# A change to a kernel

A Trainium2 kernel in raw Bass. Each change is traced through the code before it is run; then its result is given, and at the end why.

## The inputs

From the reference program:

~~~python
kernel_name = 'mk_gnn_ffn_d4_gnn_r32_64c004'
~~~

The reference program's inputs, by name, type and shape:

~~~text
x: float32 [3125, 256]
src: int32 [50000]
dst: int32 [50000]
edge_attr_4: float32 [50000, 4]
edge_attr_8: float32 [50000, 8]
L0_gnn_W: float32 [256, 256]
L0_gnn_a: float32 [512]
L0_ffn_router_w: float32 [32, 256]
L0_ffn_router_b: float32 [32]
L0_ffn_W1: float32 [32, 256, 64]
L0_ffn_b1: float32 [32, 64]
L0_ffn_W2: float32 [32, 64, 256]
L0_ffn_b2: float32 [32, 256]
L1_gnn_w1_s: float32 [64, 64]
L1_gnn_w1_v: float32 [64, 64]
L1_gnn_wsc_s: float32 [64, 64]
L1_gnn_wsc_v: float32 [64, 64]
L1_gnn_w2_s: float32 [128, 64]
L1_gnn_w2_v: float32 [128, 64]
L1_gnn_fc_w1: float32 [8, 64]
L1_gnn_fc_w2: float32 [64, 64]
L1_gnn_fc_w3: float32 [64, 256]
L1_gnn_g_s: float32 [64]
L1_gnn_g_v: float32 [64]
L1_ffn_router_w1: float32 [256, 128]
L1_ffn_router_b1: float32 [128]
L1_ffn_router_w2: float32 [128, 6]
L1_ffn_router_b2: float32 [6]
L1_ffn_expert_w1: float32 [6, 256, 256]
L1_ffn_expert_b1: float32 [6, 256]
L1_ffn_expert_w2: float32 [6, 256, 256]
L1_ffn_expert_b2: float32 [6, 256]
L1_ffn_expert_w3: float32 [6, 256, 256]
L1_ffn_expert_b3: float32 [6, 256]
L2_gnn_Wq: float32 [256, 256]
L2_gnn_bq: float32 [256]
L2_gnn_Wk: float32 [256, 256]
L2_gnn_bk: float32 [256]
L2_gnn_Wv: float32 [256, 256]
L2_gnn_bv: float32 [256]
L2_gnn_Wo: float32 [256, 256]
L2_gnn_bo: float32 [256]
L2_gnn_W1: float32 [256, 512]
L2_gnn_b1: float32 [512]
L2_gnn_W2: float32 [512, 256]
L2_gnn_b2: float32 [256]
L2_gnn_g1: float32 [256]
L2_gnn_be1: float32 [256]
L2_gnn_g2: float32 [256]
L2_gnn_be2: float32 [256]
L2_ffn_Wr: float32 [256, 8]
L2_ffn_br: float32 [8]
L2_ffn_W1: float32 [8, 256, 256]
L2_ffn_b1: float32 [8, 256]
L2_ffn_g1: float32 [8, 256]
L2_ffn_be1: float32 [8, 256]
L2_ffn_m1: float32 [8, 256]
L2_ffn_v1: float32 [8, 256]
L2_ffn_W2: float32 [8, 256, 256]
L2_ffn_b2: float32 [8, 256]
L2_ffn_g2: float32 [8, 256]
L2_ffn_be2: float32 [8, 256]
L2_ffn_m2: float32 [8, 256]
L2_ffn_v2: float32 [8, 256]
L2_ffn_Wo: float32 [8, 256, 256]
L2_ffn_bo: float32 [8, 256]
L3_gnn_W: float32 [4, 256, 64]
L3_gnn_att: float32 [4, 128]
L3_ffn_router_w: float32 [8, 256]
L3_ffn_w1: float32 [8, 256, 256]
L3_ffn_b1: float32 [8, 256]
L3_ffn_w2: float32 [8, 256, 256]
L3_ffn_b2: float32 [8, 256]
~~~

## The kernel

This version passes the check below. Parts that the changes do not touch are left out, as marked.

~~~python
from collections import namedtuple
from contextlib import ExitStack
import concourse.bass as bass
from concourse import mybir
FP = mybir.dt.float32
BF = mybir.dt.bfloat16
F16 = mybir.dt.float16
I32 = mybir.dt.int32
U32 = mybir.dt.uint32
ALU = mybir.AluOpType
ACT = mybir.ActivationFunctionType
AX = mybir.AxisListType
# ... lines 13 to 15 left out
NT = 25
# ... lines 17 to 33 left out
        self.sem, self.base, self.n, self.step = sem, base, n, step
    def at(self, i):
        return self.sem, self.base + (i + 1) * self.step
# ... lines 37 to 41 left out
        self.marks = marks
    def sem(self, i):
        return self.marks[i % len(self.marks)].sem
    def at(self, i):
        return self.marks[i % len(self.marks)].at(i // len(self.marks))
# ... lines 47 to 51 left out
        self.sem, self.n = sem, 0
    def up(self):
        self.n += 1
        return self.sem
    def now(self):
        return self.sem, self.n
def due(i, lag, n):
    return [i - lag] if 0 <= i - lag < n else []
def build(nc, A, out, stop=8):
    ctx = ExitStack()
    with ctx:
# ... lines 63 to 67 left out
        def marks(name, n, step=1):
            if name not in counted:
                counted[name] = [ctx.enter_context(nc.semaphore(name)), 0]
            m = Marks(counted[name][0], counted[name][1], n, step)
            counted[name][1] += n * step
            return m
        def ring(name, buffers, n, transfers=1, first=0):
            return Ring([marks(f"{name}{first + b}", len(range(b, n, buffers)), 16 * transfers) for b in range(buffers)])
        P, V, S, Q = [Own(ctx.enter_context(nc.semaphore(f"own_{n}"))) for n in ("pe", "dve", "act", "pool")]
        X = sb("X", [128, NT, D])
# ... lines 78 to 89 left out
        mv = sb("mv", [128, NT, 2])
        eps = sb("eps", [128, 3])
        TAF = sb("TAF", [128, NH])
        rstd = sb("rstd", [128, NT])
# ... lines 94 to 127 left out
        PB = [ctx.enter_context(nc.psum_tensor(f"PB{i}", [128, 512], FP)) for i in range(8)]
# ... lines 129 to 150 left out
        made = marks("made", 1)
# ... lines 152 to 154 left out
        def setup():
            ici = XNT[:, 1, NP_ - NC:NP_].bitcast(I32)
            def pool(e):
# ... lines 158 to 168 left out
                e.iota(ici, pattern=[[1, NC]], base=0, channel_multiplier=0).then_inc(made.sem, 1)
                e.wait_ge(*consts.last)
            def dve(e):
                e.memset(ones[:, :], 1.0)
                e.memset(onesb[:, :], 1.0)
                e.memset(eps[:, 0:1], 1e-5)
                e.memset(eps[:, 1:2], 1e-3)
                e.memset(eps[:, 2:3], NOBODY)
                e.memset(X[:, NT - 1, :], 0.0)
                e.wait_ge(*made.last)
# ... lines 179 to 193 left out
        def rank(T, n, E, table, ntt, bits, pos=None, scratch=None):
# ... lines 195 to 202 left out
            W = region([128, n])
# ... lines 204 to 297 left out
        late = {}
        def tile_stats(e, t):
            if t == 0:
                late["layer"] = late.get("layer", -1) + 1
            head = late.get(("head", late["layer"]))
            e.bn_stats(out=stats[:, t, :], in_=X[:, t, :]).then_inc(V.up(), 1)
            bn[t] = V.now()
            if t:
                e.wait_ge(*bn[t - 1])
                m = e.bn_aggr(out=mv[:, t - 1, :], in_=stats[:, t - 1, :])
                if head and t % 5 == 0:
                    m.then_inc(head.norm.moments.sem, 1)
                else:
                    m.then_inc(V.up(), 1)
            if head and t >= head.LAG:
                head.dve_normal(e, t - head.LAG)
        class Norm:
            def __init__(self, parts=1):
                self.moments = marks("moments", parts)
                self.deviations = marks("deviations", parts)
            def dve_last(self, e):
                e.wait_ge(*bn[NT - 1])
                e.bn_aggr(out=mv[:, NT - 1, :], in_=stats[:, NT - 1, :]).then_inc(self.moments.sem, 1)
                self.dve_rstd(e)
            def dve_rstd(self, e):
                e.wait_ge(*self.deviations.last)
                e.reciprocal(rstd[:, :], rstd[:, :]).then_inc(V.up(), 1)
                e.wait_ge(*V.now())
            def act(self, e, scale=1.0):
                e.wait_ge(*self.moments.last)
                e.activation(rstd[:, :], mv[:, :, 1], ACT.Sqrt, bias=eps[:, 0:1], scale=scale).then_inc(self.deviations.sem, 1)
            def act_part(self, e, t):
                if t == 0 or (t % 5 == 3 and t < NT - 5):
                    h = -(-t // 5)
                    of = slice(5 * h, 5 * h + 5)
                    e.wait_ge(*self.moments.at(h))
                    e.activation(rstd[:, of], mv[:, of, 1], ACT.Sqrt, bias=eps[:, 0:1], scale=1.0).then_inc(
                        self.deviations.sem, 1)
            def act_all(self, e, src, waste):
                e.wait_ge(*x_in.last)
                for t in range(NT):
                    m = e.activation(waste[:, t, :], src[:, t, :], ACT.Copy, scale=1.0 / D, accum_out=mv[:, t, 0:1])
                m.then_inc(S.up(), 1)
                e.wait_ge(*S.now())
                for t in range(NT):
                    m = e.activation(waste[:, t, :], src[:, t, :], ACT.Square, bias=mv[:, t, 0:1], scale=-1.0,
                                     accum_out=mv[:, t, 1:2])
                m.then_inc(self.moments.sem, 1)
                self.act(e, 1.0 / D)
        def normal(e, dst, src, t):
            return e.tensor_scalar(dst, src[:, t, :], mv[:, t, 0:1], rstd[:, t:t + 1], ALU.subtract, ALU.mult)
        class Turns:
            def __init__(self, xn, nb, bank=0, names=("rows", "turned", "xnt")):
                self.xn, self.nb, self.bank = xn, nb, bank
                self.norm = None
# ... lines 353 to 370 left out
            def act(self, e, t):
                if self.norm:
                    self.norm.act_part(e, t)
                e.wait_ge(*self.turned.at(t))
                e.activation(XNT[:, :, t * 128:(t + 1) * 128],
                             PB[self.bank + t % 2][:, 0:256].rearrange("p (k n) -> p k n", k=2), ACT.Copy).then_inc(self.xnt.sem, 1)
            def act_affine(self, e, t, gc, bc):
                e.wait_ge(*self.turned.at(t))
                e.activation(XNT[:, 0, t * 128:(t + 1) * 128], PB[self.bank + t % 2][:, 0:128], ACT.Identity,
                             bias=bc[:, 0:1], scale=gc[:, 0:1])
                e.activation(XNT[:, 1, t * 128:(t + 1) * 128], PB[self.bank + t % 2][:, 128:256], ACT.Identity,
                             bias=bc[:, 1:2], scale=gc[:, 1:2]).then_inc(self.xnt.sem, 1)
        class Head:
            LAG = 7
            def __init__(self, layer, norm, turns):
                self.norm, self.turns = norm, turns
                turns.norm = norm
                late["head", layer] = self
            def dve_normal(self, e, t):
                if t % 5 == 0:
                    of = slice(t, t + 5)
                    e.wait_ge(*self.norm.deviations.at(t // 5))
                    e.reciprocal(rstd[:, of], rstd[:, of]).then_inc(V.up(), 1)
                    e.wait_ge(*V.now())
                normal(e, self.turns.xn[:, t, :], X, t).then_inc(self.turns.rows.sem, 1)
            def dve_last(self, e):
                e.wait_ge(*bn[NT - 1])
                e.bn_aggr(out=mv[:, NT - 1, :], in_=stats[:, NT - 1, :]).then_inc(self.norm.moments.sem, 1)
# ... lines 399 to 402 left out
        class Sort:
# ... lines 404 to 568 left out
            def act_move(self, e, c):
# ... lines 570 to 576 left out
                for k in range(2):
                    m = e.activation(self.L[:, c % self.RB, k, :], self.lanes[:, b % 2, j, :], ACT.Copy,
                                     scale=self.N2[:, c, k:k + 1])
# ... lines 580 to 602 left out
        class Fine:
            BLOCKS, ROWS, ROUNDS = 4, NC // 4, 16
            def __init__(self, turn_bank, back_bank):
# ... lines 606 to 613 left out
                self.taken = marks("selected", 1)
# ... lines 615 to 628 left out
            def dve_take(self, e):
                n, KT = self.ROWS, self.KT
                e.wait_ge(*self.turned.last)
                e.tensor_copy(KT[0:n].rearrange("p b l -> p (b l)"), PB[self.bank][0:n, :]).then_inc(self.taken.sem, 1)
                self.at = [self.taken.last] * self.BLOCKS
# ... lines 634 to 664 left out
        def l0_gnn():
            K, O = [region([128, EC], I32) for _ in range(2)]
# ... lines 667 to 686 left out
            mixed = marks("mixed", 1)
            wx = marks("wx", 1)
            norm = Norm()
# ... lines 690 to 763 left out
            def pe_project(e):
# ... lines 765 to 769 left out
                m.then_inc(mixed.sem, 1)
# ... lines 771 to 784 left out
            def act_project(e):
                norm.act_all(e, X, xflat.rearrange("p (t d) -> p t d", d=D))
                for i in range(NT + 2):
# ... lines 788 to 791 left out
                    for t in due(i, 2, NT):
# ... lines 793 to 796 left out
                        e.activation(hb[:, t % 4, 0:257], PB[2 + t % 2][:, 0:257], ACT.Copy).then_inc(h_kept.sem, 1)
            def dve_project(e):
                e.wait_ge(*mixed.last)
# ... lines 800 to 811 left out
            GB, OB, TB, EB = 6, 9, 3, 4
# ... lines 813 to 837 left out
            x_done = marks("x_done", NT)
# ... lines 839 to 923 left out
            def act_edges(e):
                e.wait_ge(*cleared.last)
                for i in range(SG + 10):
                    for g in due(i, 8, SG):
# ... lines 928 to 931 left out
                        for j in range(G):
                            m = e.activation(msg[:, g % 2, j, 0:258], Gt[:, g % GB, j, :], ACT.Copy,
                                             scale=ev[:, g % EB, j:j + 1])
                            if j % 2:
                                m.then_inc(weighed.sem, 1)
                    for g in due(i, 7, SG):
                        e.wait_ge(*leaked.at(g))
                        e.activation(ev[:, g % EB, :], lr[:, g % EB, :], ACT.Exp, scale=-1.0).then_inc(weight.sem, 1)
                    for g in due(i, 3, SG):
# ... lines 941 to 943 left out
                        e.activation(OHT[:, g % TB, :], PB[g % 2][:, :], ACT.Copy).then_inc(oht_kept.sem, 1)
                    act_dst(e, i)
                e.wait_ge(*rowsums.last)
                for t in range(NT):
                    e.activation(ACC[:, t, 0:256], ACC[:, t, 0:256], ACT.Relu, scale=rs[:, t:t + 1]).then_inc(scaled.sem, 1)
            def dve_edges(e):
# ... lines 950 to 981 left out
                e.reciprocal(rs, rs).then_inc(rowsums.sem, 1)
                for t in range(NT):
                    e.wait_ge(*scaled.at(t))
                    e.tensor_tensor(X[:, t, :], X[:, t, :], ACC[:, t, 0:256], ALU.add).then_inc(x_done.sem, 1)
                    e.wait_ge(*x_done.at(t))
# ... lines 987 to 1013 left out
        class LinearRouter:
# ... lines 1015 to 1024 left out
            def sp(self, e):
                e.dma_start(self.w, halves_of(self.weight)).then_inc(self.weights.sem, 16)
                if self.b is not None:
                    e.dma_start(self.b, self.bias.partition_broadcast(128)).then_inc(self.weights.sem, 16)
# ... lines 1029 to 1060 left out
        class HiddenRouter:
# ... lines 1062 to 1097 left out
            def act(self, e, turns):
                for i in range(NT + 4):
# ... lines 1100 to 1103 left out
                    for g in (g for g in range(7) if i == min(NT, 4 * g + 4) + 1):
                        n0, n1 = g * 512, min(NP_, (g + 1) * 512)
                        e.wait_ge(*self.hidden.at(g))
                        e.activation(self.rh[:, n0:n1], PB[2 + g % 2][:, 0:n1 - n0], ACT.Relu,
                                     bias=self.b1).then_inc(self.hidden_kept.sem, 1)
# ... lines 1109 to 1114 left out
        class Softmax:
# ... lines 1116 to 1121 left out
            def dve(self, e, lgt):
# ... lines 1123 to 1129 left out
                e.reciprocal(mx, mx).then_inc(V.up(), 1)
# ... lines 1131 to 1155 left out
        class TwoBySoftmax:
# ... lines 1157 to 1161 left out
            def dve(self, e, lgt, top, ix, rw):
# ... lines 1163 to 1169 left out
                e.reciprocal(rw[:, 0, :], d).then_inc(V.up(), 1)
# ... lines 1171 to 1177 left out
        class TwoByShare:
# ... lines 1179 to 1181 left out
            def dve(self, e, lgt, top, ix, rw):
# ... lines 1183 to 1189 left out
                e.reciprocal(d, d).then_inc(V.up(), 1)
# ... lines 1191 to 1196 left out
        def routed(begun, E, K, NS, dims, W, B, columns, func, router, choose, keep=False, fine=None, last=False,
                   head=None):
# ... lines 1199 to 1227 left out
            norm = Norm(5 if head else 1)
            turns = Turns(xs, NT)
            if head:
                head = Head(layer, norm, turns)
# ... lines 1232 to 1239 left out
            assert not head or not low or cur[0] <= at
# ... lines 1241 to 1250 left out
            made = marks("relued", NS)
            stored = ring("gathered" if direct else "rec_in", YB, NS, first=NB)
            returned = ring("rec_in", 5, 5, 2) if direct else ring("gathered", 4, NT)
            x_done = marks("x_done", NT, K)
            def x_at(n):
                return x_done.sem, x_done.base + n + 1
# ... lines 1257 to 1268 left out
            def sp(e):
                if head:
# ... lines 1271 to 1273 left out
                if not head:
# ... lines 1275 to 1293 left out
                else:
                    e.wait_ge(*rows_out.last)
                    for i in range(NS + 2 * top_l + 4):
                        for s in due(i, 2 * top_l + 4, NS):
                            e.wait_ge(*made.at(s))
# ... lines 1299 to 1303 left out
            def pe(e):
                if not head:
# ... lines 1306 to 1312 left out
                if fine:
                    e.wait_ge(*fine.taken.last)
# ... lines 1315 to 1317 left out
                for i in range(NS + 2 * top_l + 3):
                    for s in due(i, 2 * top_l + 2, NS):
                        tile = tile_of(e, f"pe{top_l}", TTR, s, E)
                        e.wait_ge(*hidden[top_l - 1].at(s))
                        if s >= 2:
                            e.wait_ge(*made.at(s - 2))
# ... lines 1324 to 1349 left out
                if fine:
                    e.wait_ge(*made.last)
                    fine.pe_back(e)
            def act(e):
                if not head:
                    e.wait_ge(*begun.last)
                    norm.act(e)
# ... lines 1357 to 1362 left out
                for i in range(NS + 2 * top_l + 2):
                    for l in range(top_l - 1, -1, -1):
                        w = min(128, dims[l + 1])
                        for s in due(i, 2 * l + 3, NS):
# ... lines 1367 to 1370 left out
                            for c in range(halves(l + 1)):
                                m = e.activation(aT[l + 1][0:w, s % 2, c * 128:(c + 1) * 128],
                                                 PB[2 + 2 * l + s % 2][0:w, c * 128:(c + 1) * 128], func,
                                                 bias=Bc[l][:, bass.ds(tile * halves(l + 1) + c, 1)])
                            m.then_inc(hidden[l].sem, 1)
                    for s in due(i, 1, NS):
# ... lines 1377 to 1379 left out
                        e.activation(aT[0][:, s % 2, :], PB[s % 2][:, 0:256], ACT.Copy).then_inc(flips_kept.sem, 1)
                if direct:
                    results_back(e, 1)
            def dve(e):
                e.wait_ge(*begun.last)
                e.memset(lgt, NOBODY).then_inc(V.up(), 1)
                if head:
                    head.dve_last(e)
                else:
                    norm.dve_last(e)
# ... lines 1390 to 1412 left out
                for i in range(NS + 2 * top_l + 1):
                    for s in due(i, 2 * top_l + 1, NS):
# ... lines 1415 to 1423 left out
                        m.then_inc(made.sem, 1)
# ... lines 1425 to 1441 left out
                for t in range(NT):
                    if direct and t % 5 == 0:
                        e.wait_ge(*returned.at(t // 5))
                    for k in range(K):
# ... lines 1446 to 1450 left out
                        if K == 1:
                            e.tensor_tensor(X[:, t, :], X[:, t, :], xs[:, n % 4, :], ALU.add).then_inc(x_done.sem, 1)
                        else:
                            e.scalar_tensor_tensor(out=X[:, t, :], in0=back[k][:, t, :], scalar=rw[:, k, t:t + 1],
                                                   in1=X[:, t, :], op0=ALU.mult, op1=ALU.add).then_inc(x_done.sem, 1)
                    if not last:
                        e.wait_ge(*x_done.at(t))
                        tile_stats(e, t)
            def pool(e):
                if direct:
# ... lines 1461 to 1464 left out
                    for i in range(NS + 2 * top_l + 4):
                        for s in due(i, 2 * top_l + 4, NS):
                            e.wait_ge(*made.at(s))
# ... lines 1468 to 1498 left out
            return Stage(pe, dve, act, pool, sp), x_done
        class Inverse:
            STEP = 5
            def __init__(self, n, NS, pos, spare):
# ... lines 1503 to 1515 left out
                self.late = region([128, NS])
# ... lines 1517 to 1528 left out
            def act(self, e):
                e.wait_ge(*self.split.last)
                e.wait_ge(*self.columned.last)
                e.activation(self.where[:, :, 1, :], self.where[:, :, 1, :], ACT.Copy, scale=self.own).then_inc(self.owned.sem, 1)
            def dve(self, e):
# ... lines 1534 to 1559 left out
                e.tensor_scalar(self.late, high, NT + 0.5, -float(NP_), ALU.is_gt, ALU.mult).then_inc(V.up(), 1)
                e.wait_ge(*V.now())
                e.scalar_tensor_tensor(out=self.none, in0=self.row, scalar=-128.0, in1=self.none, op0=ALU.add, op1=ALU.add)
                e.scalar_tensor_tensor(out=self.late, in0=self.row, scalar=-128.0, in1=self.late, op0=ALU.add,
                                       op1=ALU.add).then_inc(V.up(), 1)
                e.wait_ge(*V.now())
                e.tensor_scalar(self.late, self.late, 0.0, None, ALU.max)
                e.tensor_copy(self.to, self.none).then_inc(V.up(), 1)
                e.wait_ge(*V.now())
                e.tensor_copy(self.source, self.late).then_inc(self.found.sem, 1)
# ... lines 1570 to 1581 left out
        def l1_ffn(begun):
            return routed(begun, 6, 2, 55, [256] * 4, [A["L1_ffn_expert_w1"], A["L1_ffn_expert_w2"], A["L1_ffn_expert_w3"]],
                          A["L1_ffn_expert_b3"], [A["L1_ffn_expert_b1c"], A["L1_ffn_expert_b2c"]], ACT.Relu, HiddenRouter,
                          TwoBySoftmax(), fine=Fine(5, 7), head=(2, late["l1"], True))
        def l3_ffn(begun):
            router = lambda: LinearRouter(A["L3_ffn_rwT"], None, 8)
            return routed(begun, 8, 2, 57, [256] * 3, [A["L3_ffn_w1"], A["L3_ffn_w2"]], A["L3_ffn_b2"],
                          [A["L3_ffn_b1c"]], ACT.Gelu, router, TwoByShare(), keep=True, last=True,
                          head=(6, late["l3 rows"], False))
        def l1_gnn(begun):
# ... lines 1592 to 1598 left out
            gb = region([128, 256])
            dn = region([128, NT])
            AG = region([128, NT, 512])
            ss = region([128, 2, NT])
# ... lines 1603 to 1608 left out
            norm = Norm()
# ... lines 1610 to 1614 left out
            GB, OB, RB = 5, 3, 12
            AT = region([128, RB, G, 12])
# ... lines 1617 to 1646 left out
            ab = region([128, 2, 512])
            abT = region([128, 2, 512])
            sq = region([128, 2, 256])
            late["l1"] = BIG - NT * D - 2 * 128 - NP_ - 13
            assert cur[0] <= late["l1"]
            degrees = marks("degrees", 1)
            roots = marks("roots", 1)
            scaled = marks("scaled", NT)
            flipped = marks("flipped0", NT)
            flips_kept = marks("flips_kept0", NT)
# ... lines 1657 to 1663 stand in the diff
            def parts(ap):
                return ap[:, 0:64], ap[:, 64:256].rearrange("p (u d) -> p d u", d=3)
            def sp(e):
                e.wait_ge(*begun.last)
                e.wait_ge(*blanks.last)
                for W, ws, wv in ((Wy, "L1_gnn_w1_s", "L1_gnn_w1_v"), (Ws, "L1_gnn_wsc_s", "L1_gnn_wsc_v")):
                    for i in range(4):
                        h, k = i % 2, i // 2
                        e.dma_start(W[64 * h:64 * h + 64, k, 64 * h:64 * h + 64],
                                    A[ws if i == 0 else wv]).then_inc(weights.sem, 16)
# ... lines 1674 to 1679 left out
                e.dma_start(gb, A["L1_gnn_g"][0, :].partition_broadcast(128)).then_inc(weights.sem, 16)
# ... lines 1681 to 1712 left out
            def pe(e):
# ... lines 1714 to 1725 left out
                for i in range(SG + 13):
# ... lines 1727 to 1738 left out
                    for g in due(i, 9, SG):
# ... lines 1740 to 1742 left out
                        for h in range(2):
                            p = slice(64 * h, 64 * h + 64)
# ... lines 1745 to 1766 left out
                for i in range(NT + 4):
                    for t in due(i, 3, NT):
                        e.wait_ge(*flips_kept.at(t))
                        if t >= 2:
                            e.wait_ge(*taken.at(t - 2))
# ... lines 1772 to 1778 left out
                        m.then_inc(mixed.sem, 1)
# ... lines 1780 to 1786 left out
            def act(e):
                e.wait_ge(*begun.last)
                norm.act(e)
                for t in range(NT):
                    turns.act(e, t)
                for t in range(NT):
# ... lines 1793 to 1795 left out
                    e.activation(hb[:, t % 4, :], PB[2 + t % 2][:, 0:256], ACT.Copy).then_inc(y_kept.sem, 1)
                for end in tab_out.ends:
                    e.wait_ge(*end)
                for i in range(SG + 13):
                    for g in due(i, 11, SG):
                        e.wait_ge(*es_w.at(g))
                        m_ = M[:, g % 3, :, 128:512].rearrange("p g (d h u) -> p g d h u", d=3, h=2)
                        for j in range(G):
                            for d in range(3):
                                m = e.activation(m_[:, j, d, 0, :], tB[:, g % 2, j, :], ACT.Copy,
                                                 scale=AT[:, g % RB, j, 1 + d:2 + d])
                        m.then_inc(spread.sem, 1)
                    for g in due(i, 10, SG):
                        if g >= 3:
                            e.wait_ge(*product.at(g - 3))
                        for h in range(2):
                            e.wait_ge(*w_done[h].at(g))
                            for j in range(2):
                                c = 2 * h + j
                                e.activation(Wt[:, g % 3, c, 0:128], PB[3 + h][:, j * 256:j * 256 + 128], ACT.Copy,
                                             scale=AT[:, g % RB, c, 0:1])
                                m = e.activation(Wt[:, g % 3, c, 128:256], PB[3 + h][:, j * 256 + 128:j * 256 + 256], ACT.Copy)
                            m.then_inc(w_kept.sem, 1)
                    for g in due(i, 8, SG):
                        e.wait_ge(*h2_done.at(g))
                        if g >= 2:
                            e.wait_ge(*w_done[1].at(g - 2))
                        e.activation(h2[:, g % 2, :], PB[2][:, 0:256], ACT.Silu, scale=0.125).then_inc(h2_kept.sem, 1)
                    for g in due(i, 6, SG):
                        e.wait_ge(*h1_done.at(g))
                        if g >= 2:
                            e.wait_ge(*h2_done.at(g - 2))
                        e.activation(h1[:, g % 2, :], PB[1][:, 0:256], ACT.Silu, scale=8.0 ** -0.5).then_inc(h1_kept.sem, 1)
                    for g in due(i, 4, SG):
                        e.wait_ge(*at_turned.at(g))
                        if g >= 2:
                            e.wait_ge(*h1_done.at(g - 2))
                        e.activation(aT[:, g % 2, :], PB[0][0:16, 0:256], ACT.Copy).then_inc(at_kept.sem, 1)
                e.wait_ge(*degrees.last)
                e.activation(dn, dn, ACT.Sqrt).then_inc(roots.sem, 1)
                for i in range(NT + 6):
                    for t in due(i, 5, NT):
                        e.wait_ge(*taken.at(t))
                        if t:
                            e.wait_ge(*squared.at(t - 1))
# ... lines 1841 to 1854 stand in the diff
                    e.memset(t, 0.0)
                e.memset(f2, 0.0).then_inc(blanks.sem, 1)
                e.memset(AG, 0.0)
                norm.dve_last(e)
                e.wait_ge(*weights.last)
                e.tensor_scalar(Wy, Wy, 0.125, None, ALU.mult)
                e.tensor_scalar(Ws, Ws, 0.125, None, ALU.mult)
                e.tensor_scalar(f3, f3, 0.125, None, ALU.mult).then_inc(V.up(), 1)
                e.wait_ge(*V.now())
                e.tensor_scalar(f3[:, 192:256], f3[:, 192:256], 0.5773502691896258, None, ALU.mult).then_inc(wy.sem, 1)
                for t in range(NT):
                    turns.dve_free(e, t)
                    s, v = parts(X[:, t, :])
                    e.tensor_scalar(xn[:, t % 4, 0:64], s, mv[:, t, 0:1], rstd[:, t:t + 1], ALU.subtract, ALU.mult)
                    e.tensor_scalar(xn[:, t % 4, 64:256].rearrange("p (d u) -> p d u", d=3), v,
                                    mv[:, t, 0:1], rstd[:, t:t + 1], ALU.subtract, ALU.mult).then_inc(turns.rows.sem, 1)
# ... lines 1871 to 1906 left out
                        e.tensor_tensor(mm_[:, :, 64:128], tS, w[:, :, 192:256], ALU.mult).then_inc(product.sem, 1)
                    for g in due(i, 11, SG):
                        e.wait_ge(*rec_in.at(g))
                        if g >= OB:
                            e.wait_ge(*summed.at(g - OB))
                        for j in range(G):
                            m = e.tensor_scalar(OH[:, g % OB, j, :], iota[:, :], SK[:, g * G + j:g * G + j + 1], None, ALU.is_equal)
                        m.then_inc(onehot.sem, 1)
                e.wait_ge(*added.last)
                e.tensor_scalar(dn, DEG[:, :], 1.0, None, ALU.max).then_inc(degrees.sem, 1)
# ... lines 1917 to 1945 stand in the diff
            return [k] if r == 0 and 0 <= k < n else []
        Lags = namedtuple("Lags", "oh turn oht side tl scan back split node top edge shift msg total add")
        class Attention:
            H, R = 2, 8
            def __init__(self, ACC, OB, TB, lags, banks):
                H, R = self.H, self.R
                self.ACC, self.OB, self.TB, self.lags = ACC, OB, TB, lags
                self.C = C = H * R
                self.S = -(-NH // R)
                self.OHB = region([128, OB, G, 128], BF)
# ... lines 1956 to 2059 left out
            def dve(self, e, logits, values, v_in):
                L, R, S = self.lags, self.R, self.S
                for i in range(NH + L.add + 1):
                    for n in turn(i, L.add, 1, NH):
                        self.add(e, n)
                    logits(e, i)
                    for s in turn(i, L.scan, R, S):
                        self.scan(e, s)
                    for s in turn(i, L.split, R, S):
# ... lines 2069 to 2074 left out
                    for s in turn(i, L.top, R, S):
                        self.maximum(e, s)
                    for p in turn(i, L.oh, 4, NG // 2):
# ... lines 2078 to 2086 left out
                    for s in turn(i, L.split, R, S):
# ... lines 2088 to 2091 left out
                    for s in turn(i, L.top, R, S):
# ... lines 2093 to 2096 left out
                    for g in turn(i, L.msg, 2, NG):
# ... lines 2098 to 2107 left out
                    for s in turn(i, L.top, R, S):
# ... lines 2109 to 2112 left out
                    for s in turn(i, L.shift, R, S):
# ... lines 2114 to 2189 left out
            def dve_shares(self, e, into, done):
# ... lines 2191 to 2198 left out
                e.reciprocal(into, den).then_inc(done.sem, 1)
# ... lines 2200 to 2211 left out
            def pe(self, e, edge_side):
                L, R, S, C = self.lags, self.R, self.S, self.C
                e.wait_ge(*self.prepared.last)
                for i in range(NH + L.total + 1):
                    for s in turn(i, L.tl, R, S):
# ... lines 2217 to 2223 left out
                    for s in turn(i, L.back, R, S):
# ... lines 2225 to 2227 left out
                    for s in turn(i, L.node, R, S):
# ... lines 2229 to 2236 left out
                    for s in turn(i, L.edge, R, S):
# ... lines 2238 to 2243 left out
                    for n in turn(i, L.total, 1, NH):
                        self.total(e, n)
                    for p in turn(i, L.turn, 4, NG // 2):
# ... lines 2247 to 2253 left out
                    for n in turn(i, L.side, 1, NH):
# ... lines 2255 to 2257 left out
            def act(self, e, values, v_in):
                L, R, S = self.lags, self.R, self.S
                e.wait_ge(*self.prepared.last)
                for i in range(NH + L.add + 1):
                    for p in turn(i, L.oht, 4, NG // 2):
# ... lines 2263 to 2267 left out
                        e.activation(self.OHT[:, b:b + 2, :].rearrange("p b n -> p (b n)"), self.OTP,
                                     ACT.Copy).then_inc(self.oht_kept.sem, 1)
                    for g in turn(i, L.msg, 2, NG):
# ... lines 2271 to 2276 left out
                        e.activation(self.OH[:, g % 2], self.OHB[:, g % self.OB], ACT.Copy).then_inc(self.widened.sem, 1)
                        for j in (2, 3):
                            for h in range(4):
                                d = slice(65 * h, 65 * h + 65)
                                m = e.activation(self.msg[:, g % 2, j, d], values(g)[:, j, d], ACT.Copy,
                                                 scale=self.W[:, s % 2, c + j, h:h + 1])
                        m.then_inc(self.weighed3.sem, 1)
                    for n in turn(i, L.add, 1, NH):
# ... lines 2285 to 2288 left out
                        e.activation(self.ACC[:, bass.ds(tile, 1), :], self.AR[:, n % 3, :].unsqueeze(1),
                                     ACT.Copy).then_inc(self.kept.sem, 1)
                    for s in turn(i, L.split, R, S):
# ... lines 2292 to 2295 left out
                        e.activation(self.PC[:, s % 2, 0:n, 0:4], self.BK[:, 0:4 * n].rearrange("p (c h) -> p c h", h=4),
                                     ACT.Copy).then_inc(self.high.sem, 1)
                        e.wait_ge(*self.rested.at(s))
                        e.activation(self.PC[:, s % 2, 0:n, 4:8], self.rest[:, 0:n], ACT.Copy).then_inc(self.middle.sem, 1)
                    for s in turn(i, L.top, R, S):
# ... lines 2301 to 2304 left out
                        e.activation(self.MXP[:, s % 2, 0:n, 0:4], self.nodes(self.MX[:, s % 2], s).rearrange("p h c -> p c h"),
                                     ACT.Copy).then_inc(self.max_high.sem, 1)
# ... lines 2307 to 2311 left out
                        e.activation(self.MXP[:, s % 2, 0:n, 4:8], self.rest[:, 0:n], ACT.Copy).then_inc(self.max_middle.sem, 1)
                    for s in turn(i, L.shift, R, S):
# ... lines 2314 to 2327 left out
        def l2_gnn(begun):
# ... lines 2329 to 2338 left out
            att = Attention(ACC, 12, 10, Lags(oh=1, turn=3, oht=4, side=SIDE, tl=16, scan=16, back=17, split=17, node=18, top=19,
# ... lines 2340 to 2346 left out
            W = region([128, 2, 768])
# ... lines 2348 to 2356 left out
            norm, norm_h = Norm(), Norm()
# ... lines 2358 to 2392 left out
            moments = marks("moments", 7)
            deviations = marks("deviations", 7)
# ... lines 2395 to 2398 left out
            mixed = marks("mixed", NT)
            taken = marks("taken", NT)
# ... lines 2401 to 2404 left out
            x_done = marks("x_done", NT)
# ... lines 2406 to 2435 left out
            def pool(e):
# ... lines 2437 to 2451 left out
                for i in range(8):
# ... lines 2453 to 2458 left out
                    for g in due(i, 1, 7):
                        for t in GT[g]:
                            e.wait_ge(*taken.at(t))
# ... lines 2462 to 2477 left out
            def pe(e):
# ... lines 2479 to 2497 left out
                for i in range(9):
                    for g in due(i, 0, 7):
                        for t in GT[g]:
                            turns_a.pe_tile(e, t)
                        for t in GT[g]:
                            e.wait_ge(*turns_a.xnt.at(t))
                            if t >= 2:
                                e.wait_ge(*taken.at(t - 2))
# ... lines 2506 to 2508 left out
                            m.then_inc(mixed.sem, 1)
# ... lines 2510 to 2522 left out
                    for g in due(i, 2, 7):
                        e.wait_ge(*up_kept.at(4 * g + 3))
                        for t in GT[g]:
                            if t >= 2:
                                e.wait_ge(*x_done.at(t - 2))
# ... lines 2528 to 2532 left out
            def act(e):
                norm.act(e)
                e.wait_ge(*norm_h.moments.last)
                e.activation(sq, sq, ACT.Sqrt, bias=eps[:, 0:1], scale=1.0).then_inc(norm_h.deviations.sem, 1)
                e.wait_ge(*weights.last)
                for i in range(NT + 3):
                    for t in due(i, 0, NT):
                        turns.act_affine(e, t, cols[:, 0, :], cols[:, 1, :])
                    for t in due(i, 2, NT):
                        e.wait_ge(*q_whole.at(t))
                        e.activation(Q3[:, 0, t, :], qf[:, t % 4, :], ACT.Copy).then_inc(q_high.sem, 1)
                    for t in due(i, 3, NT):
                        e.wait_ge(*q_rest.at(t))
                        e.activation(Q3[:, 1, t, :], qt[:, t % 4, :], ACT.Copy).then_inc(q_middle.sem, 1)
# ... lines 2547 to 2552 left out
                for i in range(8):
                    for g in due(i, 0, 7):
                        for t in GT[g]:
                            turns_a.act(e, t)
                            e.activation(HN[:, t, :], X[:, t, :], ACT.Identity, bias=drop[:, t:t + 1],
                                         scale=dev[:, t:t + 1]).then_inc(normed.sem, 1)
# ... lines 2559 to 2561 left out
                    for g in due(i, 0, 7):
                        e.wait_ge(*moments.at(g))
                        e.activation(rstd[:, GT[g][0]:GT[g][-1] + 1], mv[:, GT[g][0]:GT[g][-1] + 1, 1], ACT.Sqrt,
                                     bias=eps[:, 0:1], scale=1.0).then_inc(deviations.sem, 1)
                    for g in due(i, 1, 7):
                        n0, n1 = g * 512, min(NP_, (g + 1) * 512)
                        for c in range(4):
# ... lines 2569 to 2571 left out
                            e.activation(hT[:, g % 2, c, 0:n1 - n0], PB[4 + c % 2][:, 0:n1 - n0], ACT.Relu,
                                         bias=b1c[:, c:c + 1]).then_inc(up_kept.sem, 1)
# ... lines 2574 to 2602 left out
            def dve(e):
                e.wait_ge(*begun.last)
                norm.dve_last(e)
                e.tensor_tensor(sq, rstd[:, :], rstd[:, :], ALU.mult).then_inc(V.up(), 1)
                e.wait_ge(*V.now())
                e.tensor_tensor(sq, sq, mv[:, :, 1], ALU.mult).then_inc(norm_h.moments.sem, 1)
                e.tensor_copy(mean, mv[:, :, 0])
                e.tensor_copy(dev, rstd[:, :]).then_inc(V.up(), 1)
                e.wait_ge(*V.now())
                e.wait_ge(*norm_h.deviations.last)
                e.reciprocal(sq, sq).then_inc(V.up(), 1)
                e.wait_ge(*V.now())
                e.tensor_tensor(rstd[:, :], rstd[:, :], sq, ALU.mult).then_inc(V.up(), 1)
# ... lines 2616 to 2660 left out
                for i in range(9):
# ... lines 2662 to 2664 left out
                    for g in due(i, 0, 7):
                        t0, t1 = GT[g][0], GT[g][-1] + 1
                        for t in GT[g]:
                            e.wait_ge(*based.at(t))
                            e.wait_ge(*mixed.at(t))
                            e.tensor_tensor(HN[:, t, :], HN[:, t, :], PB[2 + t % 2][:, 0:256], ALU.add).then_inc(taken.sem, 1)
                            e.wait_ge(*taken.at(t))
# ... lines 2672 to 2675 left out
                        m.then_inc(moments.sem, 1)
                        e.wait_ge(*deviations.at(g))
                        e.reciprocal(rstd[:, t0:t1], rstd[:, t0:t1]).then_inc(V.up(), 1)
# ... lines 2679 to 2682 left out
                    for g in due(i, 2, 7):
                        for t in GT[g]:
                            e.wait_ge(*residual.at(t))
                            e.wait_ge(*down.at(t))
                            e.tensor_tensor(X[:, t, :], X[:, t, :], PB[6 + t % 2][:, 0:256], ALU.add).then_inc(x_done.sem, 1)
                            e.wait_ge(*x_done.at(t))
                            tile_stats(e, t)
            return Stage(pe, dve, act, pool, sp), x_done
        def l2_ffn(begun):
# ... lines 2692 to 2697 left out
            W = [region([128, 2, 2, D]) for _ in range(3)]
# ... lines 2699 to 2706 left out
            norm = Norm()
# ... lines 2708 to 2729 left out
            x_done = Marks(added.sem, added.base + len(outs) - NT, NT, 1)
# ... lines 2731 to 2795 left out
            def act(e):
# ... lines 2797 to 2801 left out
                for i in range(NI + 1):
# ... lines 2803 to 2810 left out
                    for l, lag in ((1, 1), (0, 0)):
                        for j in due(i, lag, NI):
# ... lines 2813 to 2819 left out
                            for c in range(2):
                                col = 2 * x + c
                                e.wait_ge(up[l].sem, up[l].base + 2 * j + c + 1)
                                e.activation(hT[l][:, j % 2, c, 0:n], PB[2 * l + c][:, 0:n], ACT.Relu,
                                             bias=par[:, 5 * l, col:col + 1],
                                             scale=par[:, 5 * l + 4, col:col + 1]).then_inc(up_kept[l].sem, 1)
            def dve(e):
# ... lines 2827 to 2843 left out
                for i in range(NI + 2):
# ... lines 2845 to 2852 left out
                    if i < 7:
# ... lines 2854 to 2865 left out
                        e.reciprocal(M, M).then_inc(V.up(), 1)
# ... lines 2867 to 2889 left out
        def l3_gnn(begun):
# ... lines 2891 to 2907 left out
            x_done = marks("x_done", NT)
# ... lines 2909 to 2919 left out
            mixed = marks("mixed", 1)
            wx = marks("wx", 1)
            norm = Norm()
# ... lines 2923 to 2957 left out
            def pe_mixed(e):
# ... lines 2959 to 2964 left out
                m.then_inc(mixed.sem, 1)
# ... lines 2966 to 2974 left out
            def dve_mixed(e):
                e.wait_ge(*mixed.last)
# ... lines 2977 to 2996 left out
            def act(e):
                norm.act(e)
                for i in range(NT + 3):
                    for t in due(i, 0, NT):
                        turns.act(e, t)
                    for t in due(i, 3, NT):
# ... lines 3003 to 3005 left out
                        e.activation(vb[:, t % 4, 0:260].rearrange("p (h d) -> p h d", h=4)[:, :, 0:64],
                                     PB[2 + t % 3][:, 0:256].rearrange("p (h d) -> p h d", h=4),
                                     ACT.Copy).then_inc(z_kept.sem, 1)
# ... lines 3009 to 3144 left out
~~~

## The check

Each version is built for the chip and then run in the instruction-level simulator with its race detector on. The run must end, and the outputs must be finite and agree with the reference within bounds. A version can fail by a data race, a semaphore race, a deadlock, NaN or inf, wrong values, a read of memory that it has not written, or a refusal by the build. The simulator fills memory that was never written with NaN and refuses most reads of bytes that still belong to an earlier tile. The race detector takes semaphore waits and drains, with what follows from them, as order. Queue order serves between TensorE's matmuls and transposes, except in the row-tile case below; on another engine it does not order a compute instruction's write after an earlier compute instruction's read, whatever the distance. It also counts as data races, when nothing orders them, two engines on one PSUM bank and 32-partition quadrant, reads included; two matmuls from different row tiles of one tiling mode into one bank and quadrant; and two Pool instructions in which different Q7 cores both read or both write the same 16 partitions, the cores being counted from each operand's start partition. A wait on an engine's compute instruction covers its earlier compute instructions. Most reads of SBUF or PSUM bytes last written under another tensor's name are refused, padding included.

## Change 1, to the kernel above

~~~diff
--- before.py
+++ after.py
@@ -1657,7 +1657,7 @@
             mixed = marks("mixed", NT)
             taken = marks("taken", NT)
             squared = marks("squared", NT)
-            rms = marks("roots", 1)
+            rms = marks("roots", 5)
             x_done = marks("x_done", NT)
             def half(m, n):
                 return m.sem, m.base + n + 1
@@ -1841,14 +1841,20 @@
                         e.activation(sq[:, 0, 0:64], R[:, t, 0:64], ACT.Square, accum_out=ss[:, 0, t:t + 1])
                         e.activation(sq[:, 1, 0:192], R[:, t, 64:256], ACT.Square,
                                      accum_out=ss[:, 1, t:t + 1]).then_inc(squared.sem, 1)
+                        if t % 5 == 4:
+                            of = slice(t - 4, t + 1)
+                            e.wait_ge(*squared.at(t))
+                            e.activation(ss[:, 0, of], ss[:, 0, of], ACT.Sqrt, bias=eps[:, 0:1], scale=1.0 / 64)
+                            e.activation(ss[:, 1, of], ss[:, 1, of], ACT.Sqrt, bias=eps[:, 0:1],
+                                         scale=1.0 / 192).then_inc(rms.sem, 1)
+                    for t in due(i, 4, NT):
+                        e.wait_ge(*mixed.at(t))
+                        e.activation(R[:, t, :], PB[2 + t % 2][:, 0:256], ACT.Copy).then_inc(taken.sem, 1)
                     for t in due(i, 2, NT):
                         e.wait_ge(*flipped.at(t))
                         if t >= 2:
                             e.wait_ge(*mixed.at(t - 2))
                         e.activation(abT[:, t % 2, :], PB[t % 2][:, :], ACT.Copy).then_inc(flips_kept.sem, 1)
-                e.wait_ge(*squared.last)
-                e.activation(ss[:, 0, :], ss[:, 0, :], ACT.Sqrt, bias=eps[:, 0:1], scale=1.0 / 64)
-                e.activation(ss[:, 1, :], ss[:, 1, :], ACT.Sqrt, bias=eps[:, 0:1], scale=1.0 / 192).then_inc(rms.sem, 1)
             def dve(e):
                 e.wait_ge(*begun.last)
                 for t in (Wy, Ws, f1):
@@ -1917,29 +1923,27 @@
                 e.wait_ge(*roots.last)
                 e.reciprocal(dn, dn).then_inc(V.up(), 1)
                 e.wait_ge(*V.now())
-                for i in range(NT + 5):
-                    for t in due(i, 4, NT):
-                        e.wait_ge(*mixed.at(t))
-                        e.tensor_copy(R[:, t, :], PB[2 + t % 2][:, 0:256]).then_inc(taken.sem, 1)
+                for i in range(NT + 10):
                     for t in due(i, 0, NT):
                         if t >= 2:
                             e.wait_ge(*flipped.at(t - 2))
                         e.tensor_scalar(ab[:, t % 2, :], AG[:, t, :], dn[:, t:t + 1], 128.0 ** -0.5,
                                         ALU.mult, ALU.mult).then_inc(scaled.sem, 1)
-                e.wait_ge(*rms.last)
-                e.reciprocal(ss, ss).then_inc(V.up(), 1)
-                e.wait_ge(*V.now())
-                for t in range(NT):
-                    e.scalar_tensor_tensor(out=R[:, t, 0:64], in0=R[:, t, 0:64], scalar=ss[:, 0, t:t + 1],
-                                           in1=gb[:, 0:64], op0=ALU.mult, op1=ALU.mult)
-                    e.scalar_tensor_tensor(out=R[:, t, 64:256], in0=R[:, t, 64:256], scalar=ss[:, 1, t:t + 1],
-                                           in1=gb[:, 64:256], op0=ALU.mult, op1=ALU.mult).then_inc(V.up(), 1)
-                    s, v = parts(X[:, t, :])
-                    e.wait_ge(*V.now())
-                    e.tensor_tensor(s, s, R[:, t, 0:64], ALU.add)
-                    e.tensor_tensor(v, v, R[:, t, 64:256].rearrange("p (d u) -> p d u", d=3), ALU.add).then_inc(x_done.sem, 1)
-                    e.wait_ge(*x_done.at(t))
-                    tile_stats(e, t)
+                    for t in due(i, 10, NT):
+                        if t % 5 == 0:
+                            e.wait_ge(*rms.at(t // 5))
+                            e.reciprocal(ss[:, :, t:t + 5], ss[:, :, t:t + 5]).then_inc(V.up(), 1)
+                            e.wait_ge(*V.now())
+                        e.scalar_tensor_tensor(out=R[:, t, 0:64], in0=R[:, t, 0:64], scalar=ss[:, 0, t:t + 1],
+                                               in1=gb[:, 0:64], op0=ALU.mult, op1=ALU.mult)
+                        e.scalar_tensor_tensor(out=R[:, t, 64:256], in0=R[:, t, 64:256], scalar=ss[:, 1, t:t + 1],
+                                               in1=gb[:, 64:256], op0=ALU.mult, op1=ALU.mult).then_inc(V.up(), 1)
+                        s, v = parts(X[:, t, :])
+                        e.wait_ge(*V.now())
+                        e.tensor_tensor(s, s, R[:, t, 0:64], ALU.add)
+                        e.tensor_tensor(v, v, R[:, t, 64:256].rearrange("p (d u) -> p d u", d=3), ALU.add).then_inc(x_done.sem, 1)
+                        e.wait_ge(*x_done.at(t))
+                        tile_stats(e, t)
             return Stage(pe, dve, act, pool, sp), x_done
         def turn(i, lag, every, n):
             k, r = divmod(i - lag, every)
~~~

### Trace

1. The diff, hunk by hunk.
 - Hunk 1: `rms` grows from 1 to 5 marks on the shared semaphore named "roots".
 - Hunk 2 (ACT tail of `l1_gnn`): a Sqrt over five columns of `ss` each time `t % 5 == 4`. The copy of `PB[2 + t % 2]` into `R[:, t, :]` with `taken` moves here at lag 4. The whole-array Sqrts after the loop go.
 - Hunk 3 (DVE tail): the R copy goes, and the loop becomes `range(NT + 10)`. The reciprocal of `ss`, the gain, the addition into X and `tile_stats` move into the loop at lag 10, with `rms.at(t // 5)` waited on every fifth tile.

2. Does `rms` count correctly? `roots` takes base b for one mark, so `rms.base` is b+1 and `rms.at(h)` is b+2+h. The increments come at t = 4, 9, 14, 19, 24, which makes five. All of them and the `roots` increment are issued on ACT in one order, and `rms.at(0..4)` is what DVE waits on. The first Sqrt carries no increment, but the wait on the second covers it. The counts agree.

3. Are the bytes of `ss` ordered? ACT at t=4 writes `ss[:, 1, 4]` with `accum_out`, increments `squared`, then executes `e.wait_ge(*squared.at(t))` before the Sqrt reads `ss[:, 0, 0:5]`. DVE inverts `ss[:, :, 0:5]` after `rms.at(0)`, while ACT writes columns 5 and up. The columns are disjoint. `sq` is still guarded by `squared.at(t - 1)`.

4. Is the moved R copy legal and ordered? ScalarE may read PSUM, and the output is `R` in SBUF. It waits `mixed.at(t)`. PE reuses the bank after `taken.at(t - 2)`, and the Square waits `taken.at(t)`. DVE writes R in place only after `rms`, behind the Squares of that tile. Where R lies is left out. Its earlier users on DVE precede `scaled(t)`, which leads through the flip and `mixed(t)` to this copy. No fault appears on the printed lines.

5. Does the ACT and PE tail cycle on itself? ACT trip i does the squares of i-5, `taken(i-4)`, then `flips_kept(i-2)`. PE trip i does `mixed(i-3)`, which needs `flips_kept(i-3)` and `taken(i-5)`. For `mixed(2)`, `flips_kept(2)` comes from ACT trip 4 and `taken(0)` from ACT trip 4, where `taken(0)` needs only `mixed(0)`, and that needs `flips_kept(0)` from trip 2. No cycle lies here. `flipped(t)` follows `scaled(t)` from DVE; the PE lines that flip are left out, but `ab` is their only source and DVE's `scaled` is what marks it.

6. Does `rms.at(h)` reach DVE in time? DVE waits for it at trip 5h+10, after issuing `scaled(5h+10)`. ACT reaches it in trip 5h+9, which needs flips up to `flips_kept(5h+6)` from trip 5h+8. For h=0, DVE trip 10 has given `scaled(0..10)` and ACT needs tiles 0 to 6. This wait closes.

7. What else does DVE wait on in the lag-10 part? It calls `tile_stats(e, t)`, which has `if head and t >= head.LAG: head.dve_normal(e, t - head.LAG)`, with `LAG = 7`. Is a head active for this layer? `late["layer"]` rises at each t == 0. The calls run over `l0_gnn`, the layer 0 FFN, then `l1_gnn`, so `l1_gnn` has number 2; the `l0_gnn` call itself is in left-out lines. `l1_ffn` passes `head=(2, late["l1"], True)`. The l3 pair agrees: `l1_ffn` 3, `l2_gnn` 4, `l2_ffn` 5, `l3_gnn` 6, and `head=(6, ...)`. `Norm(5)` needs five moments, and only the `head and t % 5 == 0` branch supplies the first four, at t = 5, 10, 15, 20. `Head.dve_last` adds the fifth. So the head is active in `l1_gnn`'s statistics.

8. DVE by hand. Trips 0 to 9 issue `scaled(0..9)`. Trip 10 issues `scaled(10)` and then tile 0's statistics. Trip 15 is tile 5, whose `bn_aggr` for tile 4 increments `moments`. Trip 17 issues `scaled(17)`, then tile 7 calls `dve_normal(e, 0)`. With t % 5 == 0 it executes `e.wait_ge(*self.norm.deviations.at(t // 5))`, which is `deviations.at(0)`.

9. Who increments `deviations` for that norm? Only `act_part`, called from `Turns.act` with `if self.norm: self.norm.act_part(e, t)`, for the turns whose `norm` was set by `Head`. Those turns belong to the `routed` stage of `l1_ffn`; `HiddenRouter.act(self, e, turns)` drives them on ACT. That code is in the ACT stream of the next stage, behind the whole `l1_gnn` `act`. `l1_gnn`'s own `turns.act` calls use other turns, whose `norm` no `Head` sets; the stage's own norm is `Norm()` of one part with an earlier base. ScalarE's queue is strict FIFO by the Trainium skill's TensorE page, and the waits are met in program order.

10. Can ACT finish `l1_gnn`'s tail while DVE stands at trip 17? DVE has issued `scaled` for tiles 0 to 17 only. ACT trip 20 executes `e.wait_ge(*flipped.at(18))`, and flip 18 needs `ab` of tile 18, which DVE would scale in trip 18. ACT therefore stops in trip 20 of 30 and never enters the next stage. DVE needs `deviations.at(0)` from that stage. The cycle is DVE trip 17, ACT of `l1_ffn`, ACT trip 20, PE flip 18, DVE trip 18.

11. Did the removed structure hold this apart? Before, DVE issued all 25 scalings and waited for `rms.last`, ACT's last instruction of the stage, before the first `tile_stats`. ACT was then free to go on and serve `deviations`. The change mixes the scaling with the statistics, and that separation is gone. Could a larger counter value satisfy the wait early? `deviations` is counted cumulatively, so earlier norms reach only this norm's base, and `at(0)` is one above it.

12. The remaining places: `x_done` still gets 25 increments at trips 10 to 34, and `due(i, 10, NT)` covers t = 0 to 24. `ab` keeps its guard `flipped.at(t - 2)`. No race is found before the stop.

13. Weighing: the cyclic wait is independent of timing, since every schedule must have DVE pass tile 7 before `scaled(18)`. The data accesses examined close. The forecast is that the run stalls in `l1_gnn` at DVE trip 17 with ACT at trip 20, a deadlock. The leftover doubt is the left-out code that strings the stages together.

Verdict before the run: it deadlocks (chance of passing: 4 in 100).

### Result

The version deadlocked.

~~~text
DeadlockException: Deadlock detected!
simulate(): machine quiescent with 18 timeline(s) still parked — deadlock:
  core 0 I-12178: parked on SemWait { wait: SyncWait { sync_type: semaphore, id: 166, ant_name: Some("scaled"), wait_mode: sem_ge_imm, wait_value: Some(44), wait_reg: None }, receive_overhead_ns: 12 }
  core 0 I-47591: parked on SemWait { wait: SyncWait { sync_type: semaphore, id: 139, ant_name: Some("deviations"), wait_mode: sem_ge_imm, wait_value: Some(4), wait_reg: None }, receive_overhead_ns: 7 }
  core 0 I-69768: parked on SemWait { wait: SyncWait { sync_type: semaphore, id: 181, ant_name: Some("flipped0"), wait_mode: sem_ge_imm, wait_value: Some(75), wait_reg: None }, receive_overhead_ns: 4 }
[cut]
~~~

## Trying a fix

Steps 8 to 10 found it. `deviations` 4 is `at(0)` above three earlier norms, DVE's wait for tile 7. `scaled` 44 is tile 18 if `l0_gnn` took 25 likely. `flipped0` 75 fits ACT's wait for that flip. Tile 7 must follow `scaled(24)`, so the lag needs 17; the message is cut.

~~~diff
--- before.py
+++ after.py
@@ -1924,5 +1924,5 @@
                 e.reciprocal(dn, dn).then_inc(V.up(), 1)
                 e.wait_ge(*V.now())
-                for i in range(NT + 10):
+                for i in range(NT + 17):
                     for t in due(i, 0, NT):
                         if t >= 2:
@@ -1930,5 +1930,5 @@
                         e.tensor_scalar(ab[:, t % 2, :], AG[:, t, :], dn[:, t:t + 1], 128.0 ** -0.5,
                                         ALU.mult, ALU.mult).then_inc(scaled.sem, 1)
-                    for t in due(i, 10, NT):
+                    for t in due(i, 17, NT):
                         if t % 5 == 0:
                             e.wait_ge(*rms.at(t // 5))
~~~

Trip 24 issues `scaled(24)` and only then tile 7 with its wait on `deviations`, so ACT and PE can drain the tail and enter `l1_ffn`. `moments.at(0)` comes at tile 5, trip 22. `rms.at(0)` and `rms.at(1)` need only scalings already issued, and the counts stay. The next stage's `xnt` waits cover ACT's last `taken`. The remaining risk is a race over the left-out placement of `R` that the deadlock hid; it weighs little. Chance of passing: 88 in 100.

The patched version passed the check.

The pass confirms that lag 17 removes the cycle; it was not run on a chip. It cures the fault. Only tiles 0 to 7 now share trips with a scaling, where lag 10 planned 0 to 14. "Tile 7 must follow `scaled(24)`" holds only while `act_part` stands behind `l1_gnn`'s ACT tail. The base of 25 for `scaled`, the base of 56 that `flipped0` 75 needs for tile 18, and the placement of R all rest on left-out lines.

## Why change 1 failed

The rule comes from the code: a queue meets its waits in program order, so a wait must not depend on an increment placed behind another wait that it itself holds up. Before the change DVE issued all 25 scalings and R copies ahead of the first `tile_stats`, so nothing in ACT's tail depended on the statistics.

A chip would hang too (not run): the hang page of the Trainium skill names an unsatisfiable set of semaphore waits as a usual cause.

The trace in hindsight. Steps 8 to 10 decided it, and they hold.

The message bears out step 7's active head and step 11's cumulative count, and settles step 13's doubt about how the stages are strung together.

Step 9 placed the `act_part` calls through `HiddenRouter`, whose calling lines are left out. Step 4's ordering of earlier uses of R and step 5's PE flip also rest on left-out lines; the patched version keeps the moved copy and passes.

To carry over. When per-tile work is moved into an earlier pipelined loop, follow its helpers into every wait. Check that the engine which must answer can reach its increment without needing later trips of the same loop, especially where that increment stands in the next stage's code.
